# A change to a kernel

A Trainium2 kernel in raw Bass. Each change is traced through the code before it is run; then its result is given, and at the end why.

## The inputs

From the reference program:

~~~python
kernel_name = 'mk_gnn_ffn_d1_gnn_r8_9b7e7c'
~~~

The reference program's inputs, by name, type and shape:

~~~text
x: float32 [1250, 768]
src: int32 [21250]
dst: int32 [21250]
L0_gnn_W1: float32 [1024, 768]
L0_gnn_att_src1: float32 [8, 128]
L0_gnn_att_dst1: float32 [8, 128]
L0_gnn_b1: float32 [1024]
L0_gnn_W2: float32 [768, 1024]
L0_gnn_att_src2: float32 [1, 768]
L0_gnn_att_dst2: float32 [1, 768]
L0_gnn_b2: float32 [768]
L0_ffn_fc1_w: float32 [384, 768]
L0_ffn_fc1_b: float32 [384]
L0_ffn_fc2_w: float32 [768, 384]
L0_ffn_fc2_b: float32 [768]
L0_ffn_gate_pair: float32 [6, 2, 768]
L0_ffn_atom_in_w: float32 [5, 384, 768]
L0_ffn_atom_in_b: float32 [5, 384]
L0_ffn_atom_out_w: float32 [5, 768, 384]
L0_ffn_atom_out_b: float32 [5, 768]
L0_ffn_balance_bias: float32 [6, 2]
~~~

## The kernel

This version passes the check below. Parts that the changes do not touch are left out, as marked.

~~~python
from contextlib import ExitStack
import concourse.bass as bass
from concourse import mybir
F32 = mybir.dt.float32
F16 = mybir.dt.float16
I32 = mybir.dt.int32
ACT = mybir.ActivationFunctionType
ALU = mybir.AluOpType
RMAX = bass.bass_isa.ReduceOp.max
N, D = 1250, 768
H, C = 8, 128
HC = H * C
FH = 384
NE = 21250
NP = 125
NT = N // NP
NG = NT // 2
GW = 2 * NP
CE = 125
NCH = NE // CE
NS = NCH // 2
NQ = (NS + 1) // 2
RING = 4
KD, KC, KF = D // 128, HC // 128, FH // 128
HALF = D // 2
NCLS, NATOM = 6, 5
SLOPE = 0.2
EPS = 1e-16
LN_EPS = 1e-5
NORM_EPS = 1e-12
FLOOR = -1e29
BANKS3 = [(0, 500), (500, 500), (1000, 250)]
TBANK = [0, 1, 6, 7, 0]
TFREE = [0, -3, -2, -1, 1]
ATOM_SRC = [(0, 3), (0, 4), (1, 3), (1, 4), (2, 3), (2, 4)]
def ds(start, size):
    return bass.ds(start, size)
def alone(engine):
    engine.nop(nofuse=True)
def freed(engine, semaphore, value):
    if not (isinstance(value, int) and value <= 0):
        engine.wait_ge(semaphore, value)
def rounds(engine, stop, body):
    body(0)
    with engine.Fori(1, stop) as i:
        body(i)
def at(hh, k, lag):
    kk = k - lag
    return (kk // NG) % 2, kk % NG, 2 * NG * hh + kk, 2 * hh + kk // NG
def gnn_ffn_kernel(nc, x, src_cols, dst_cols, dst_rows, W1, W1T, as1T, ad1T, b1c, W2, W2T, as2T, ad2T,
                   b2, fc1T, fc1b, fc2T, fc2b, gate_pair, atom_inT, atom_inb, atom_outT, atom_outb,
                   balance, out):
    h1_d = nc.dram_tensor("h1_scratch", (N, HC), F32).ap()
    row_d = nc.dram_tensor("src_logit_rows", (H, 2, N), F32).ap()
    lc_d = nc.dram_tensor("log_count_scratch", (N, N), F32).ap()
    ctx = ExitStack()
    with ctx:
        def sb(name, shape, dt=F32, where=ctx):
            return where.enter_context(nc.sbuf_tensor(name, shape, dt))
        def sem(name):
            return ctx.enter_context(nc.semaphore(name))
        ident = sb("ident", [128, 128])
# ... lines 63 to 65 left out
        watt1 = sb("watt1", [128, KD, 2 * H])
        watt2 = sb("watt2", [128, KC, 2])
        nad1 = sb("nad1", [NP, H, NT])
# ... lines 69 to 81 left out
        atom_w = [sb(f"atom_w{i}", [128, KD * FH], F32, w_ctx) for i in range(2)]
# ... lines 83 to 91 left out
        LC = sb("LC", [NP, NT, N])
        p1 = ExitStack()
        w1_sb = sb("w1_sb", [128, KD, HC], F32, p1)
        xT = [sb(f"xT{p}", [128, KD, NP], F32, p1) for p in range(2)]
        h1st = [sb(f"h1st{p}", [NP, HC], F32, p1) for p in range(2)]
        pad1 = sb("pad1", [128, 308], F32, p1)
        xin = [sb(f"xin{p}", [NP, D], F32, p1) for p in range(2)]
        xn = [sb(f"xn{p}", [NP, D], F32, p1) for p in range(2)]
        rows1 = sb("rows1", [H, 2, N], F32, p1)
        iota16 = sb("iota16", [CE, N], F16, p1)
        srci = sb("srci", [CE, NCH], I32, p1)
        dsti = sb("dsti", [CE, NCH], I32, p1)
        srcf = sb("srcf", [CE, NCH + 2], F32, p1)
        dstf = sb("dstf", [CE, NCH + 2], F32, p1)
        dsr = sb("dsr", [NS, 2 * CE], I32, p1)
        ohs = [sb(f"ohs{a}", [CE, N], F16, p1) for a in range(RING)]
# ... lines 108 to 126 left out
        PT = [sb(f"PT{s}", [NP, NT, GW], F32, p3) for s in range(2)]
# ... lines 128 to 130 left out
        L = [sb(f"L{r}", [NP, N], F32, p3) for r in range(4)]
# ... lines 132 to 149 left out
        gp = sb("gp", [NCLS, 2, D], F32, tok_ctx)
# ... lines 151 to 163 left out
        bo = sb("bo", [NCLS, 2, D], F32, p4)
# ... lines 165 to 174 left out
        atom_b = sb("atom_b", [128, NATOM * KF], F32, p4)
# ... lines 176 to 178 left out
        bal = sb("bal", [NCLS, 2], F32, p4)
# ... lines 180 to 186 left out
        bank = [ctx.enter_context(nc.psum_tensor(f"bank{b}", [128, 512], F32)) for b in range(8)]
        consts_made = sem("consts_made")
        att_in, w1n_in, w1_in, w2n_in, w2_in = (sem(n) for n in ("att_in", "w1n_in", "w1_in", "w2n_in", "w2_in"))
        ffn_in, bias_in, edges_in = sem("ffn_in"), sem("bias_in"), sem("edges_in")
        wattp, watt_done = sem("wattp"), sem("watt_done")
        x_in = [sem(f"x_in{p}") for p in range(2)]
        stat_step, rstd_ready, xn_ready, xt_full, xT_ready = (
            sem(n) for n in ("stat_step", "rstd_ready", "xn_ready", "xt_full", "xT_ready"))
        logit_full, logit_done, h1_full, h1_out = (sem(n) for n in ("logit_full", "logit_done", "h1_full", "h1_out"))
        h1_stored = [sem(f"h1_stored{p}") for p in range(2)]
        rows_stored = sem("rows_stored")
        span_step, span_max, spans_ready = sem("span_step"), sem("span_max"), sem("spans_ready")
        oh_ready = [sem(f"oh_ready{a}") for a in range(RING)]
        oh_used = [sem(f"oh_used{a}") for a in range(RING)]
        cnt_full, ln_done, lc_done, lc_stored = (sem(n) for n in ("cnt_full", "ln_done", "lc_done", "lc_stored"))
        head_in = [sem(f"head_in{q}") for q in range(2)]
        asb_in = [sem(f"asb_in{q}") for q in range(2)]
        nadh_done, stt_done, max_done, nm_ready = (sem(n) for n in ("nadh_done", "stt_done", "max_done", "nm_ready"))
# ... lines 205 to 207 left out
        tile_ready, h2_full, h2a_done, h2b_done = (sem(n) for n in ("tile_ready", "h2_full", "h2a_done", "h2b_done"))
# ... lines 209 to 221 left out
        atom_in_sem = [sem(f"atom_in_sem{i}") for i in range(3)]
        atom_used, cls_in, hid_done = sem("atom_used"), sem("cls_in"), sem("hid_done")
# ... lines 224 to 230 left out
        def _(sp):
            def load_x(p, t):
                sp.dma_start(xin[p][:, :], x[ds(t * NP, NP), :]).then_inc(x_in[p], 16)
            def store_h1(p, i):
                sp.wait_ge(h1_out, 2 * i + (p + 1))
                sp.dma_start(h1_d[ds((2 * i + p) * NP, NP), :], h1st[p][:, :]).then_inc(h1_stored[p], 16)
            def store_lc(p, i):
                sp.wait_ge(lc_done, 2 * i + (p + 1))
                sp.dma_start(lc_d[ds((2 * i + p) * NP, NP), :], LC[:, ds(2 * i + p, 1), :]
                             .rearrange("p t n -> p (t n)")).then_inc(lc_stored, 16)
# ... lines 241 to 253 left out
            with sp.Fori(0, NG - 1) as i:
                for p in range(2):
                    sp.wait_ge(xn_ready, 2 * i + (p + 1))
                    load_x(p, 2 * i + p + 2)
                    store_lc(p, i + 1)
                    store_h1(p, i)
            sp.wait_ge(logit_done, NT)
            sp.dma_start(row_d, rows1[:, :, :]).then_inc(rows_stored, 16)
            def load_features(q, h):
                sp.dma_start(h1s[q][:, :, :], h1_d[:, ds(h * C, C)].rearrange("(s p) c -> p s c", p=NP)
                             ).then_inc(head_in[q], 16)
            def load_logits(q, h):
                row = row_d[ds(h, 1), :, :].rearrange("a b n -> a (b n)")
                sp.dma_start(asb[q][:, :, :].rearrange("p b n -> p (b n)"), row.to_broadcast([NP, 2 * N])
                             ).then_inc(asb_in[q], 16)
# ... lines 269 to 274 left out
            for p in range(2):
                sp.wait_ge(h1_stored[p], 16 * NG)
            for q in range(2):
                load_features(q, q)
# ... lines 279 to 289 left out
            sp.wait_ge(lc_stored, 16 * NT)
            def lc_load(i):
                for j in range(2):
                    if i > 0:
                        sp.wait_ge(max5, 2 * i + j - 1)
                    t = 2 * i + j
                    sp.dma_start(LCt[j][:, :], lc_d[t * NP:(t + 1) * NP, :]).then_inc(lct_in[j], 16)
            def out_store(i):
                for j in range(2):
                    first = NCLS if i == j == 0 else 0
                    t = 2 * i + j
                    sp.wait_ge(out_done[j], i + 1)
                    sp.dma_start(out[t * NP + first:(t + 1) * NP, :], ost[j][first:NP, :]
                                 ).then_inc(out_stored[j], 16)
            lc_load(0)
            sp.dma_start(fc1_sb[:, :, :], fc1T.rearrange("(k p) n -> p k n", p=128)).then_inc(ffn_in, 16)
            sp.dma_start(fc2_sb[:, :, :], fc2T.rearrange("(k p) n -> p k n", p=128)).then_inc(ffn_in, 16)
            sp.dma_start(fc2b_sb[:, :], fc2b.to_broadcast([NP, D])).then_inc(bias_in, 16)
            sp.wait_ge(h2_full, NT)
            sp.dma_start(b2_sb[:, :], b2.to_broadcast([NP, D])).then_inc(bias_in, 16)
            lc_load(1)
            lc_load(2)
            for i in range(3, NG):
                lc_load(i)
                out_store(i - 3)
            for i in range(NG - 3, NG - 1):
                out_store(i)
            sp.wait_ge(cls_done, 1)
            sp.dma_start(out[0:NCLS, :], tok_x[:, :]).then_inc(cls_stored, 16)
            out_store(NG - 1)
            for j in range(2):
                sp.wait_ge(out_stored[j], 16 * NG)
            sp.wait_ge(cls_stored, 16)
        @block.gpsimd
        def _(pool):
            pool.memset(ident[:, :], 0.0).then_inc(consts_made, 1)
            pool.wait_ge(consts_made, 1)
            pool.affine_select(out=ident[:, :], in_=ident[:, :], compare_op=ALU.not_equal, fill=1.0,
# ... lines 328 to 330 left out
            pool.iota(iota16[:, :], pattern=[[1, N]], base=0, channel_multiplier=0,
                      allow_small_or_imprecise_dtypes=True).then_inc(consts_made, 1)
            pool.iota(tlo[:, :], pattern=[[NP, NT]], base=0, channel_multiplier=0,
                      allow_small_or_imprecise_dtypes=True).then_inc(consts_made, 1)
            pool.iota(cidx[:, 0:1], pattern=[[0, 1]], base=NS, channel_multiplier=-1,
                      allow_small_or_imprecise_dtypes=True).then_inc(consts_made, 1)
            pool.iota(cidx[:, 1:2], pattern=[[0, 1]], base=1, channel_multiplier=1,
                      allow_small_or_imprecise_dtypes=True).then_inc(consts_made, 1)
            pool.memset(powers[:, 0:1], -0.5).then_inc(powers_set, 1)
            pool.memset(powers[:, 1:4], 0.5).then_inc(powers_set, 1)
            def rstd_of(p, i):
                pool.wait_ge(stat_step, 3 * (2 * i + p) + 3)
                pool.tensor_tensor(rstd[p][:, :], var[p][:, :], powers[:, 0:1], ALU.pow).then_inc(rstd_ready, 1)
# ... lines 344 to 351 left out
            def load_x5(i, j):
                t = 2 * i + j
                pool.dma_start(x5[j][:, :], x[t * NP:(t + 1) * NP, :]).then_inc(x5_in[j], 16)
# ... lines 355 to 371 left out
            for j in range(2):
                load_x5(0, j)
            pool.wait_ge(bias_in, 16 * 4)
            add_biases(0)
            pool.wait_ge(gate_step, 5)
            pool.tensor_tensor(sr[:, :], sq[:, :], powers[0:NCLS, 1:4], ALU.pow).then_inc(gate_root, 1)
            for i in range(1, NG):
                add_biases(i)
        @block.scalar
        def _(act):
            act.wait_ge(edges_in, 48)
            act.dma_start(w1n_sb[:, :, :], W1.rearrange("(h c) d -> c h d", c=C)).then_inc(w1n_in, 16)
            act.dma_start(w1_sb[:, :, :], W1T.rearrange("(k p) n -> p k n", p=128)).then_inc(w1_in, 16)
            act.dma_start(b1_sb[:, :], b1c).then_inc(bias_in, 16)
            act.dma_start(fc1b_sb[:, :], fc1b).then_inc(bias_in, 16)
            def rows_turned(p, i):
                act.wait_ge(xt_full, 2 * i + (p + 1))
                freed(act, h1_full, 2 * i + (p - 1))
                act.copy(xT[p][:, 0:4, :], bank[3][:, 0:4 * NP].rearrange("p (k n) -> p k n", k=4))
                act.copy(xT[p][:, 4:6, :], bank[4][:, 0:2 * NP].rearrange("p (k n) -> p k n", k=2)
                         ).then_inc(xT_ready, 1)
            def log_counts(p, i):
                act.wait_ge(cnt_full, 2 * i + (p + 1))
                for b, (c0, w) in enumerate(BANKS3):
                    last = act.activation(LC[:, ds(2 * i + p, 1), c0:c0 + w].rearrange("p t n -> p (t n)"),
                                          bank[b][0:NP, 0:w], ACT.Ln, bias=tiny[:, 0:1], scale=2.0)
                last.then_inc(ln_done, 1)
            def features_out(p, i):
                act.wait_ge(h1_full, 2 * i + (p + 1))
                freed(act, h1_stored[p], 16 * i)
                for half in range(2):
                    c = act.copy(h1st[p][:, half * 512:(half + 1) * 512], bank[6 + half][0:NP, :])
                c.then_inc(h1_out, 1)
            def tile_out(i):
                for p in range(2):
                    rows_turned(p, i)
                    log_counts(p, i + 1)
                    features_out(p, i)
# ... lines 410 to 415 left out
            for p in range(2):
                features_out(p, NG - 1)
            def exp(hh, k, first=False, last=False):
                if last:
                    return
                q, g, n, h = at(hh, k, 0)
                act.wait_ge(nm_ready, n + 1)
                for j in range(2):
                    r, t = (2 * k + j) % 4, 2 * g + j
                    e = act.activation(L[r][:, :], L[r][:, :], ACT.Exp, bias=nm[q][:, t:t + 1], scale=1.0,
                                       accum_out=den[q][:, t:t + 1])
                e.then_inc(exp_done, 1)
            def evac(hh, k, first=False, last=False):
                lag = 1
                if (first and k < lag) or (last and k - lag >= 2 * NG):
                    return
                q, g, n, h = at(hh, k, lag)
                for b in range(5):
                    act.wait_ge(tb_full, NG * n + b + 1)
                    if b == 0 and not (first and k - lag < 2):
                        act.wait_ge(agg_done, n + -1)
                    act.copy(PT[(k - lag) % 2][:, 2 * b:2 * b + 2, :],
                             bank[TBANK[b]][0:NP, 0:2 * GW].rearrange("p (s n) -> p s n", s=2)
                             ).then_inc(tb_evac, 1)
            def rdb_copy(hh, k, first=False, last=False):
                lag = 2
                if (first and k < lag) or (last and k - lag >= 2 * NG):
                    return
                q, g, n, h = at(hh, k, lag)
                act.wait_ge(rdb_full, n + 1)
                if not (first and k - lag < 2):
                    act.wait_ge(mul_done, n + -1)
                i = (k - lag) % 2
                act.copy(rdb[i][:, :], bank[4 + i][:, 0:GW]).then_inc(rdb_ready, 1)
            def relu(hh, k, first=False, last=False):
                lag = 4
                if (first and k < lag) or (last and k - lag >= 2 * NG):
                    return
                q, g, n, h = at(hh, k, lag)
                act.wait_ge(mul_done, n + 1)
                act.activation(hT[:, ds(h, 1), g * GW:(g + 1) * GW].rearrange("c h n -> c (h n)"),
                               tmp[(k - lag) % 2][:, :], ACT.Relu, bias=b1_sb[:, ds(h, 1)], scale=1.0
                               ).then_inc(relu_done, 1)
            def step(hh, k, **at_end):
                evac(hh, k, **at_end)
                rdb_copy(hh, k, **at_end)
                exp(hh, k, **at_end)
                relu(hh, k, **at_end)
            act.wait_ge(bias_in, 16 * 2)
            for p in range(2):
                act.wait_ge(h1_stored[p], 16 * NG)
            for k in range(2 * NG):
                step(0, k, first=True)
            with act.Fori(1, H // 2) as hh:
                for k in range(2 * NG):
                    step(hh, k)
            for k in range(2 * NG, 2 * NG + 4):
# ... lines 473 to 477 left out
            def tile_of_hT(p, i):
                freed(act, h2_full, 2 * i + (p - 1))
                act.copy(h1Tt[p][:, :, :], hT[:, :, ds((2 * i + p) * NP, NP)]).then_inc(tile_ready, 1)
            def h2_out(p, i):
                act.wait_ge(h2_full, 2 * i + (p + 1))
                act.copy(h2[:, ds(2 * i + p, 1), 0:HALF].rearrange("p t n -> p (t n)"),
                         bank[2 * p][0:NP, 0:HALF]).then_inc(h2a_done, 1)
            tile_of_hT(0, 0)
            tile_of_hT(1, 0)
            with act.Fori(0, NG - 1) as i:
                for p in range(2):
                    h2_out(p, i)
                    tile_of_hT(p, i + 1)
            atoms = [(atom_inT, a) for a in range(NATOM)] + [(atom_outT, a) for a in range(NATOM)]
            def load_atom(s):
                which, a = atoms[s]
                if s >= 3:
                    act.wait_ge(atom_used, s - 2)
                act.dma_start(atom_w[s % 3][:, :].rearrange("p (k n) -> p k n", k=KD if s < NATOM else KF),
                              which[a].rearrange("(k p) n -> p k n", p=128)).then_inc(atom_in_sem[s % 3], 16)
            def exp_5(i):
                act.wait_ge(nm5_ready, i + 1)
                for j in range(2):
                    e = act.activation(L5[j][:, :], L5[j][:, :], ACT.Exp, bias=nm5[:, j:j + 1], scale=1.0,
                                       accum_out=den5[:, j:j + 1])
                e.then_inc(exp5, 1)
            def evac_5(i, first=False):
                for b in range(5):
                    act.wait_ge(t5_full, 5 * i + b + 1)
                    if b == 0 and not first:
                        act.wait_ge(agg5, 2 * i)
                    act.copy(PT5[:, 2 * b:2 * b + 2, :],
                             bank[b % 2][0:NP, 0:2 * GW].rearrange("p (s n) -> p s n", s=2)).then_inc(t5_evac, 1)
            def ffn_5(i, tokens=False):
                for c in range(3):
                    act.wait_ge(y_full, 3 * i + c + 1)
                    act.copy(yT[:, 2 * c:2 * c + 2, :, :], bank[(c + 1) % 2][:, 0:2 * GW]
                             .rearrange("p (k j n) -> p k j n", k=2, j=2)).then_inc(y_evac, 1)
                if tokens:
                    act.wait_ge(y_evac, 3)
                    act.copy(tokT[:, :, :], yT[:, :, 0, 0:NCLS]).then_inc(tokT_done, 1)
                act.wait_ge(hid_full, i + 1)
                for m in range(KF):
                    g = act.activation(gT[:, m, :], bank[6 + m // 2][:, (m % 2) * GW:(m % 2 + 1) * GW], ACT.Gelu,
                                       bias=fc1b_sb[:, m:m + 1], scale=1.0)
                g.then_inc(gelu_done, 1)
            def hidden_of_atoms(group, atoms_from, atoms_to):
                for a in range(atoms_from, atoms_to):
                    for m in range(KF):
                        c = HALF + (a * KF + m) * 8
                        g = act.activation(hid[:, a * KF + m, :], bank[7][:, c:c + NCLS], ACT.Gelu,
                                           bias=atom_b[:, a * KF + m:a * KF + m + 1], scale=1.0)
                    g.then_inc(hid_done, 1)
            act.dma_start(atom_b[:, :], atom_inb).then_inc(cls_in, 16)
            exp_5(0)
            for p in range(2):
                h2_out(p, NG - 1)
            act.wait_ge(h2_full, NT)
            for s in range(3):
                load_atom(s)
            act.dma_start(gp[:, :, :], gate_pair).then_inc(cls_in, 16)
            act.dma_start(bal[:, :], balance).then_inc(cls_in, 16)
            for r, rows in enumerate(([r for _, r in ATOM_SRC], [l for l, _ in ATOM_SRC])):
                for n in range(0, NCLS):
                    act.dma_start(bo[n:n + 1, r, :], atom_outb[rows[n]:rows[n] + 1, :]).then_inc(cls_in, 16)
            evac_5(0, first=True)
            exp_5(1)
            evac_5(1)
            ffn_5(0, tokens=True)
            act.wait_ge(cls_in, 16 * 15)
            hidden_of_atoms(0, 0, 3)
            for s in range(3, 6):
                load_atom(s)
            exp_5(2)
            evac_5(2)
            ffn_5(1)
            hidden_of_atoms(1, 3, NATOM)
            act.wait_ge(gate_step, 12)
            act.activation(lg[2][:, :], lg[1][:, :], ACT.Exp).then_inc(gate_exp, 1)
            for s in range(6, 8):
                load_atom(s)
            exp_5(3)
            evac_5(3)
            ffn_5(2)
            exp_5(4)
            evac_5(4)
            for s in range(8, 10):
                load_atom(s)
            ffn_5(3)
            ffn_5(4)
        @block.tensor
        def _(pe):
            def clear(begin):
                for b, (c0, w) in enumerate(BANKS3):
                    mm = pe.matmul(bank[b][0:NP, 0:w], zeros16[:, 0:NP], iota16[:, c0:c0 + w],
                                   start=begin, stop=not begin, skip_group_check=True)
                return mm
            def count_edges(p, i):
                count = pe.value_load(spans[0:1, ds(2 * i + (NT + p), 1)], min_val=1, max_val=NQ)
                before = pe.value_load(spans[0:1, ds(2 * i + (2 * NT + p), 1)], min_val=0, max_val=NQ * NT)
                freed(pe, ln_done, 2 * i + p)
                clear(True)
                with pe.Fori(0, count) as c:
                    for a in range(RING):
                        pe.wait_ge(oh_ready[a], before + c + 1)
                        for b, (c0, w) in enumerate(BANKS3):
                            mm = pe.matmul(bank[b][0:NP, 0:w], ohd[a][:, :], ohs[a][:, c0:c0 + w],
                                           start=False, stop=False, skip_group_check=True)
                        mm.then_inc(oh_used[a], 1)
                clear(False).then_inc(cnt_full, 1)
            pe.wait_ge(consts_made, 5)
            pe.wait_ge(spans_ready, 1)
# ... lines 590 to 600 left out
            def turn(p, i):
                pe.wait_ge(xn_ready, 2 * i + (p + 1))
                freed(pe, xT_ready, 2 * i + p)
                for k in range(KD):
                    b, c = (3, k) if k < 4 else (4, k - 4)
                    mm = pe.transpose(bank[b][:, c * NP:(c + 1) * NP], xn[p][:, k * 128:(k + 1) * 128],
                                      ident[0:NP, 0:NP])
                mm.then_inc(xt_full, 1)
            def logit_products(p, i):
                pe.wait_ge(xT_ready, 2 * i + (p + 1))
                freed(pe, logit_done, 2 * i + p)
                for k in range(KD):
                    pe.matmul(bank[5][0:H, 0:NP], watt1[:, k, 0:H], xT[p][:, k, :],
                              start=(k == 0), stop=(k == KD - 1))
                for k in range(KD):
                    mm = pe.matmul(bank[5][0:NP, 128:128 + H], xT[p][:, k, :], watt1[:, k, H:2 * H],
                                   start=(k == 0), stop=(k == KD - 1))
                mm.then_inc(logit_full, 1)
            def products(p, i):
                freed(pe, h1_out, 2 * i + p)
                for half in range(2):
                    for k in range(KD):
                        mm = pe.matmul(bank[6 + half][0:NP, :], xT[p][:, k, :],
                                       w1_sb[:, k, half * 512:(half + 1) * 512],
                                       start=(k == 0), stop=(k == KD - 1))
                mm.then_inc(h1_full, 1)
            def tile_products(i):
                for p in range(2):
                    turn(p, i)
                    count_edges(p, i + 1)
                    logit_products(p, i)
                    products(p, i)
            rounds(pe, NG - 1, tile_products)
            pe.wait_ge(w2n_in, 16)
            pe.wait_ge(ln_done, NT)
            for c in range(KC):
                for k in range(KD):
                    mm = pe.matmul(bank[0][:, 2 * c:2 * c + 2], w2n_sb[:, k, c * 128:(c + 1) * 128],
                                   att2[:, :, k], start=(k == 0), stop=(k == KD - 1))
            mm.then_inc(wattp, 1)
            for p in range(2):
                turn(p, NG - 1)
                logit_products(p, NG - 1)
            for p in range(2):
                products(p, NG - 1)
            def turn_bank(hh, k, b, first=False, last=False):
                lag = 1
                if (first and k < lag) or (last and k - lag >= 2 * NG):
                    return
                q, g, n, h = at(hh, k, lag)
                if b == 0:
                    pe.wait_ge(exp_done, n + 1)
                if not (first and k == lag and b < 4):
                    pe.wait_ge(tb_evac, NG * n + TFREE[b])
                for s in range(2):
                    for j in range(2):
                        mm = pe.transpose(bank[TBANK[b]][0:NP, (2 * s + j) * NP:(2 * s + j + 1) * NP],
                                          L[(2 * (k - lag) + j) % 4][:, (2 * b + s) * NP:(2 * b + s + 1) * NP],
                                          ident[0:NP, 0:NP])
                mm.then_inc(tb_full, 1)
            def aggregate(hh, k, b, first=False, last=False):
                lag = 2
                if (first and k < lag) or (last and k - lag >= 2 * NG):
# ... lines 664 to 674 left out
                if b == 4:
                    mm.then_inc(agg_done, 1)
            def spread(hh, k, first=False, last=False):
                lag = 2
                if (first and k < lag) or (last and k - lag >= 2 * NG):
# ... lines 680 to 690 left out
            def step(hh, k, **at_end):
                for b in range(4):
                    turn_bank(hh, k, b, **at_end)
                spread(hh, k, **at_end)
                aggregate(hh, k, 0, **at_end)
                turn_bank(hh, k, 4, **at_end)
                for b in range(1, 5):
                    aggregate(hh, k, b, **at_end)
            pe.wait_ge(watt_done, 3)
            pe.wait_ge(h1_out, NT)
            for k in range(2 * NG):
                step(0, k, first=True)
# ... lines 703 to 711 left out
            def second_features(p, i):
                pe.wait_ge(tile_ready, 2 * i + (p + 1))
                freed(pe, h2a_done, 2 * i + (p - 1))
                freed(pe, h2b_done, 2 * i + (p - 1))
                for b, (c0, w) in enumerate(((0, HALF), (HALF, HALF + 2))):
                    for k in range(KC):
                        mm = pe.matmul(bank[2 * p + b][0:NP, 0:w], h1Tt[p][:, k, :], w2_sb[:, k, c0:c0 + w],
                                       start=(k == 0), stop=(k == KC - 1))
                mm.then_inc(h2_full, 1)
            def spread_logits(p, i):
                pe.wait_ge(h2b_done, 2 * i + (p + 1))
                freed(pe, row_out, 2 * i + (p - 1))
                pe.matmul(bank[4 + p][0:NP, 0:NP], as2c[p][:, 0:1].to_broadcast([NP, NP]), ident[0:NP, 0:NP],
                          start=True, stop=True).then_inc(row_full, 1)
# ... lines 726 to 757 left out
            def aggregate_5(i, j):
                if j == 0:
                    pe.wait_ge(t5_evac, 5 * i + 5)
                freed(pe, x2_done[j], i)
                for b in range(2):
                    for s in range(NT):
                        mm = pe.matmul(bank[2 + 2 * j + b][0:NP, 0:HALF], PT5[:, s, j * NP:(j + 1) * NP],
                                       h2[:, s, b * HALF:(b + 1) * HALF], start=(s == 0), stop=(s == NT - 1))
                mm.then_inc(agg5, 1)
# ... lines 767 to 800 left out
            def ffn_down(i, j):
                if j == 0:
                    pe.wait_ge(gelu_done, i + 1)
                    if i < 2:
                        pe.wait_ge(hid_done, (3, NATOM)[i])
                else:
                    pe.wait_ge(out_done[0], i + 1)
                for b in range(2):
                    for m in range(KF):
                        mm = pe.matmul(bank[6 + b][0:NP, 0:HALF], gT[:, m, j * NP:(j + 1) * NP],
                                       fc2_sb[:, m, b * HALF:(b + 1) * HALF], start=(m == 0), stop=(m == KF - 1))
                mm.then_inc(ffn_full, 1)
# ... lines 813 to 848 left out
        def _(dve):
# ... lines 850 to 853 left out
            dve.wait_ge(consts_made, 8)
            dve.tensor_scalar(a1[:, :], tlo[:, :], cmax[:, 0:1], None, ALU.is_le).then_inc(span_step, 1)
            dve.tensor_scalar(a2[:, :], tlo[:, :], float(NP - 1), cmin[:, 0:1], ALU.add, ALU.is_ge
                              ).then_inc(span_step, 1)
            dve.wait_ge(span_step, 4)
            dve.tensor_tensor(a3[:, :], a1[:, :], a2[:, :], ALU.mult).then_inc(span_step, 1)
            dve.wait_ge(span_step, 5)
            dve.tensor_scalar(vv[:, 0:NT], a3[:, :], cidx[:, 0:1], None, ALU.mult).then_inc(span_step, 1)
            dve.tensor_scalar(vv[:, NT:2 * NT], a3[:, :], cidx[:, 1:2], None, ALU.mult).then_inc(span_step, 1)
            dve.memset(srcf[:, NCH:NCH + 2], -1.0)
            dve.memset(dstf[:, NCH:NCH + 2], -1.0)
# ... lines 865 to 868 left out
            dve.wait_ge(span_max, 1)
            dve.tensor_scalar(sp0[:, 0:NT], vr[0:1, 0:NT], -1.0, float(NS), ALU.mult, ALU.add).then_inc(span_step, 1)
            dve.wait_ge(span_step, 9)
            dve.tensor_scalar(sp0[:, 0:NT], sp0[:, 0:NT], float(NS - 1), None, ALU.min).then_inc(span_step, 1)
            dve.wait_ge(span_step, 10)
            dve.tensor_tensor(hi0[:, :], vr[0:1, NT:2 * NT], sp0[:, 0:NT], ALU.subtract).then_inc(span_step, 1)
            dve.wait_ge(span_step, 11)
            dve.tensor_scalar(hi0[:, :], hi0[:, :], 1.0, 0.5, ALU.max, ALU.mult).then_inc(span_step, 1)
            dve.wait_ge(span_step, 12)
            dve.tensor_scalar(hi0[:, :], hi0[:, :], 0.25, None, ALU.add).then_inc(span_step, 1)
            dve.wait_ge(span_step, 13)
            dve.tensor_scalar(hi0[:, :], hi0[:, :], 2.0 ** 23, None, ALU.add).then_inc(span_step, 1)
            dve.wait_ge(span_step, 14)
            dve.tensor_scalar(sp0[:, NT:2 * NT], hi0[:, :], -2.0 ** 23, None, ALU.add).then_inc(span_step, 1)
            dve.memset(sp0[:, 2 * NT:2 * NT + 1], 0.0).then_inc(span_step, 1)
            for t in range(1, NT):
# ... lines 885 to 889 left out
            def one_hots(p, i):
                start = dve.value_load(spans[0:1, ds(2 * i + p, 1)], min_val=0, max_val=NS - 1)
                count = dve.value_load(spans[0:1, ds(2 * i + (NT + p), 1)], min_val=1, max_val=NQ)
                before = dve.value_load(spans[0:1, ds(2 * i + (2 * NT + p), 1)], min_val=0, max_val=NQ * NT)
                with dve.Fori(0, count) as c:
                    pair = (start + 2 * c).with_bounds(min_val=0, max_val=NS - 1)
                    for a in range(RING):
                        dve.wait_ge(oh_used[a], before + c + 1)
                        dve.tensor_scalar(ohs[a][:, :], iota16[:, :], srcf[:, ds(2 * pair + a, 1)], None,
                                          ALU.is_equal)
                        dve.tensor_scalar(ohd[a][:, :], iota16[:, ds((2 * i + p) * NP, NP)],
                                          dstf[:, ds(2 * pair + a, 1)], None, ALU.is_equal
                                          ).then_inc(oh_ready[a], 1)
            def mend(p, i):
                dve.wait_ge(ln_done, 2 * i + (p + 1))
                v = LC[:, ds(2 * i + p, 1), :].rearrange("p t n -> p (t n)")
                dve.scalar_tensor_tensor(v, v, 1e30, v, ALU.mult, ALU.min).then_inc(lc_done, 1)
            def statistics(p, i):
                t = 2 * i + p
                dve.wait_ge(x_in[p], 16 * (i + 1))
                for b in range(2):
                    s = dve.bn_stats(stats[p][:, b, :], xin[p][:, b * HALF:(b + 1) * HALF])
                s.then_inc(stat_step, 1)
                dve.wait_ge(stat_step, 3 * t + 1)
                alone(dve)
                dve.bn_aggr(mv[p][:, :], stats[p][:, :, :]).then_inc(stat_step, 1)
                dve.wait_ge(stat_step, 3 * t + 2)
                dve.tensor_scalar(var[p][:, :], mv[p][:, 1:2], LN_EPS, None, ALU.add).then_inc(stat_step, 1)
            def normalise(p, i):
                t = 2 * i + p
                dve.wait_ge(rstd_ready, t + 1)
                freed(dve, xt_full, t - 1)
                dve.tensor_scalar(xn[p][:, :], xin[p][:, :], mv[p][:, 0:1], rstd[p][:, 0:1],
                                  ALU.subtract, ALU.mult).then_inc(xn_ready, 1)
            def logits_out(p, i):
                t = 2 * i + p
                dve.wait_ge(logit_full, t + 1)
                dve.tensor_copy(rows1[:, 0, ds(t * NP, NP)], bank[5][0:H, 0:NP])
                dve.tensor_scalar(rows1[:, 1, ds(t * NP, NP)], bank[5][0:H, 0:NP], SLOPE, None, ALU.mult)
                dve.tensor_scalar(nad1[:, :, ds(t, 1)].rearrange("p h t -> p (h t)"), bank[5][0:NP, 128:128 + H],
                                  SLOPE - 1.0, None, ALU.mult).then_inc(logit_done, 1)
            dve.wait_ge(spans_ready, 1)
            for p in range(2):
                one_hots(p, 0)
            statistics(0, 0)
            normalise(0, 0)
            for p in range(2):
# ... lines 937 to 940 left out
            def features(i):
                for p in range(2):
                    one_hots(p, i + 1)
                    statistics(1 - p, i + p)
                    normalise(1 - p, i + p)
                    mend(p, i + 1)
                    logits_out(p, i)
# ... lines 948 to 951 left out
            both = bank[0][:, 0:2 * KC].rearrange("p (k c) -> p k c", k=KC)
            dve.tensor_copy(watt2[:, :, :], both).then_inc(watt_done, 1)
            dve.tensor_copy(w2_sb[:, :, D:D + 2], both).then_inc(watt_done, 1)
            for p in range(2):
                logits_out(p, NG - 1)
            dve.wait_ge(lc_done, NT)
            dve.wait_ge(rows_stored, 16)
            def logits(hh, k, first=False, last=False):
                if last:
                    return
                q, g, n, h = at(hh, k, 0)
                if g == 0:
                    dve.wait_ge(asb_in[q], 16 * (hh + 1))
                    dve.tensor_copy(nadh[q][:, :], nad1[:, ds(h, 1), :].rearrange("p h t -> p (h t)")
                                    ).then_inc(nadh_done, 1)
                    dve.wait_ge(nadh_done, h + 1)
                for j in range(2):
                    r, t = (2 * k + j) % 4, 2 * g + j
                    if not (first and k < 2):
                        dve.wait_ge(tb_full, NG * n + -NG)
                    dve.scalar_tensor_tensor(L[r][:, :], asb[q][:, 1, :], nadh[q][:, t:t + 1], asb[q][:, 0, :],
                                             ALU.add, ALU.max).then_inc(stt_done, 1)
                for j in range(2):
                    r, t = (2 * k + j) % 4, 2 * g + j
                    dve.wait_ge(stt_done, 2 * n + (j + 1))
                    alone(dve)
                    dve.tensor_tensor_reduce(out=L[r][:, :], in0=L[r][:, :], in1=LC[:, t, :], scale=1.0,
                                             scalar=-3e38, op0=ALU.add, op1=ALU.max,
                                             accum_out=mx[q][:, t:t + 1]).then_inc(max_done, 1)
                dve.wait_ge(max_done, 2 * n + 2)
                dve.tensor_scalar(nm[q][:, 2 * g:2 * g + 2], mx[q][:, 2 * g:2 * g + 2], FLOOR, -1.0,
                                  ALU.max, ALU.mult).then_inc(nm_ready, 1)
            def reciprocals(hh, k, first=False, last=False):
                lag = 1
                if (first and k < lag) or (last and k - lag >= 2 * NG):
                    return
                q, g, n, h = at(hh, k, lag)
                dve.wait_ge(exp_done, n + 1)
                dve.tensor_scalar(dn[q][:, 2 * g:2 * g + 2], den[q][:, 2 * g:2 * g + 2], EPS, None, ALU.add
                                  ).then_inc(dn_done, 1)
                dve.wait_ge(dn_done, n + 1)
                dve.reciprocal(rden[q][:, 2 * g:2 * g + 2], dn[q][:, 2 * g:2 * g + 2]).then_inc(rden_ready, 1)
            def multiply(hh, k, first=False, last=False):
                lag = 3
                if (first and k < lag) or (last and k - lag >= 2 * NG):
                    return
                q, g, n, h = at(hh, k, lag)
                dve.wait_ge(agg_done, n + 1)
                dve.wait_ge(rdb_ready, n + 1)
                if not (first and k - lag < 2):
                    dve.wait_ge(relu_done, n + -1)
                i = (k - lag) % 2
                dve.tensor_tensor(tmp[i][:, :], bank[2 + i][:, 0:GW], rdb[i][:, :], ALU.mult).then_inc(mul_done, 1)
            def step(hh, k, **at_end):
                logits(hh, k, **at_end)
                reciprocals(hh, k, **at_end)
                multiply(hh, k, **at_end)
# ... lines 1009 to 1016 left out
            def h2_out(p, i):
                t = 2 * i + p
                dve.wait_ge(h2_full, t + 1)
                last = bank[2 * p + 1]
                dve.tensor_copy(as2c[p][:, :], last[0:NP, HALF:HALF + 1])
                dve.tensor_scalar(nad2[:, ds(t, 1)], last[0:NP, HALF + 1:HALF + 2], SLOPE - 1.0, None, ALU.mult)
                dve.tensor_copy(h2[:, ds(t, 1), HALF:D].rearrange("p t n -> p (t n)"), last[0:NP, 0:HALF]
                                ).then_inc(h2b_done, 1)
            def row_of(source, t, start, width):
                dve.wait_ge(row_full, t + 1)
                dve.tensor_copy(asb2[:, 0, ds(start, width)], source[0:NP, 0:width])
                dve.tensor_scalar(asb2[:, 1, ds(start, width)], source[0:NP, 0:width], SLOPE, None, ALU.mult
                                  ).then_inc(row_out, 1)
            def tile_row(p, i):
                row_of(bank[4 + p], 2 * i + p, (2 * i + p) * NP, NP)
# ... lines 1032 to 1041 left out
            def reciprocals_5(i):
                dve.wait_ge(exp5, i + 1)
                dve.tensor_scalar(dn5[:, :], den5[:, :], EPS, None, ALU.add).then_inc(dn5_done, 1)
                dve.wait_ge(dn5_done, i + 1)
                dve.reciprocal(rden5[:, :], dn5[:, :]).then_inc(rden5_done, 1)
# ... lines 1047 to 1088 left out
            def out_5(i, j, first=False):
                dve.wait_ge(ffn_full, 2 * i + (j + 1))
                dve.wait_ge(x2f_done[j], i + 1)
                if not first:
                    dve.wait_ge(out_stored[j], 16 * i)
                for b in range(2):
                    c = slice(b * HALF, (b + 1) * HALF)
                    s = dve.tensor_tensor(ost[j][:, c], bank[6 + b][0:NP, 0:HALF], x2f[j][:, c], ALU.add)
                s.then_inc(out_done[j], 1)
            steps = [0]
            def link(ins):
                steps[0] += 1
                ins.then_inc(gate_step, 1)
                dve.wait_ge(gate_step, steps[0])
            def save_tokens():
                dve.wait_ge(y_ready, 1)
                dve.tensor_copy(tok_y[:, :], y5[0][0:NCLS, :])
                dve.tensor_copy(tok_x[:, :], x2[0][0:NCLS, :]).then_inc(tok_saved, 1)
# ... lines 1107 to 1123 left out
            def gate_weights():
                dve.wait_ge(gate_exp, 1)
                link(dve.tensor_reduce(g1[1][:, :], lg[2][:, :], mybir.AxisListType.X, ALU.add))
                link(dve.reciprocal(g1[2][:, :], g1[1][:, :]))
                link(dve.tensor_scalar(lg[3][:, :], lg[2][:, :], g1[2][:, 0:1], None, ALU.mult))
                link(dve.tensor_tensor(g1[3][:, :], lg[3][:, 1:2], lg[3][:, 0:1], ALU.is_gt))
                link(dve.tensor_scalar(g1[4][:, :], g1[3][:, :], -1.0, 1.0, ALU.mult, ALU.add))
                link(dve.tensor_tensor(g1[5][:, :], g1[3][:, :], lg[3][:, 1:2], ALU.mult))
                link(dve.tensor_tensor(g1[0][:, :], g1[4][:, :], lg[3][:, 0:1], ALU.mult))
            def pick_hidden():
                dve.wait_ge(pick_zero, 1)
                dve.wait_ge(hid_done, NATOM)
                for n, (l, r) in enumerate(ATOM_SRC):
                    for a_from, a_to in ((l, r), (r, l)):
                        dve.tensor_copy(pick[:, a_to, :, n], hid[:, a_from * KF:(a_from + 1) * KF, n]
                                        ).then_inc(pick_done, 1)
            def add_route(r, used, weight):
                dve.wait_ge(atom_used, used)
                for b in range(2):
                    c = slice(b * HALF, (b + 1) * HALF)
                    s = dve.tensor_tensor(cw[:, r, c], bank[6 + b][0:NCLS, 0:HALF], bo[:, r, c], ALU.add)
                s.then_inc(cand_read, 1)
                dve.wait_ge(cand_read, 2 - r)
                return dve.scalar_tensor_tensor(tok_x[:, :], cw[:, r, :], weight[:, 0:1], tok_x[:, :],
                                                ALU.mult, ALU.add)
# ... lines 1149 to 1184 left out
def kernel(**inputs):
# ... lines 1186 to 1218 left out
    for name, value in fed.items():
        value = np.ascontiguousarray(value)
        arrays[f"in_{name}"] = value
        args.append(nc.dram_tensor(f"in_{name}", value.shape, mybir.dt.from_np(value.dtype), kind="ExternalInput").ap())
    out = nc.dram_tensor("out_0", (N, D), F32, kind="ExternalOutput").ap()
# ... lines 1224 to 1227 left out
~~~

## The check

Each version is built for the chip and then run in the instruction-level simulator with its race detector on. The run must end, and the outputs must be finite and agree with the reference within bounds. A version can fail by a data race, a semaphore race, a deadlock, NaN or inf, wrong values, a read of memory that it has not written, or a refusal by the build. The simulator fills memory that was never written with NaN and refuses most reads of bytes that still belong to an earlier tile.

## Change 1, to the kernel above

~~~diff
--- before.py
+++ after.py
@@ -98,6 +98,7 @@
         xin = [sb(f"xin{p}", [NP, D], F32, p1) for p in range(2)]
         xn = [sb(f"xn{p}", [NP, D], F32, p1) for p in range(2)]
         rows1 = sb("rows1", [H, 2, N], F32, p1)
+        tile_rows = [sb(f"tile_rows{p}", [2 * H, NP], F32, p1) for p in range(2)]
         iota16 = sb("iota16", [CE, N], F16, p1)
         srci = sb("srci", [CE, NCH], I32, p1)
         dsti = sb("dsti", [CE, NCH], I32, p1)
@@ -192,7 +193,8 @@
         x_in = [sem(f"x_in{p}") for p in range(2)]
         stat_step, rstd_ready, xn_ready, xt_full, xT_ready = (
             sem(n) for n in ("stat_step", "rstd_ready", "xn_ready", "xt_full", "xT_ready"))
-        logit_full, logit_done, h1_full, h1_out = (sem(n) for n in ("logit_full", "logit_done", "h1_full", "h1_out"))
+        logit_full, logit_rows, column_full, logit_done, h1_full, h1_out = (
+            sem(n) for n in ("logit_full", "logit_rows", "column_full", "logit_done", "h1_full", "h1_out"))
         h1_stored = [sem(f"h1_stored{p}") for p in range(2)]
         rows_stored = sem("rows_stored")
         span_step, span_max, spans_ready = sem("span_step"), sem("span_max"), sem("spans_ready")
@@ -257,7 +259,7 @@
                     load_x(p, 2 * i + p + 2)
                     store_lc(p, i + 1)
                     store_h1(p, i)
-            sp.wait_ge(logit_done, NT)
+            sp.wait_ge(logit_rows, NT)
             sp.dma_start(row_d, rows1[:, :, :]).then_inc(rows_stored, 16)
             def load_features(q, h):
                 sp.dma_start(h1s[q][:, :, :], h1_d[:, ds(h * C, C)].rearrange("(s p) c -> p s c", p=NP)
@@ -301,19 +303,41 @@
                     sp.wait_ge(out_done[j], i + 1)
                     sp.dma_start(out[t * NP + first:(t + 1) * NP, :], ost[j][first:NP, :]
                                  ).then_inc(out_stored[j], 16)
+            atoms = [(atom_inT, a) for a in range(NATOM)] + [(atom_outT, a) for a in range(NATOM)]
+            def load_atom(s):
+                which, a = atoms[s]
+                if s >= 3:
+                    sp.wait_ge(atom_used, s - 2)
+                sp.dma_start(atom_w[s % 3][:, :].rearrange("p (k n) -> p k n", k=KD if s < NATOM else KF),
+                             which[a].rearrange("(k p) n -> p k n", p=128)).then_inc(atom_in_sem[s % 3], 16)
             lc_load(0)
+            sp.dma_start(atom_b[:, :], atom_inb).then_inc(cls_in, 16)
             sp.dma_start(fc1_sb[:, :, :], fc1T.rearrange("(k p) n -> p k n", p=128)).then_inc(ffn_in, 16)
             sp.dma_start(fc2_sb[:, :, :], fc2T.rearrange("(k p) n -> p k n", p=128)).then_inc(ffn_in, 16)
             sp.dma_start(fc2b_sb[:, :], fc2b.to_broadcast([NP, D])).then_inc(bias_in, 16)
+            lc_load(1)
             sp.wait_ge(h2_full, NT)
             sp.dma_start(b2_sb[:, :], b2.to_broadcast([NP, D])).then_inc(bias_in, 16)
-            lc_load(1)
+            for s in range(3):
+                load_atom(s)
+            sp.dma_start(gp[:, :, :], gate_pair).then_inc(cls_in, 16)
+            sp.dma_start(bal[:, :], balance).then_inc(cls_in, 16)
+            for r, rows in enumerate(([r for _, r in ATOM_SRC], [l for l, _ in ATOM_SRC])):
+                for n in range(0, NCLS):
+                    sp.dma_start(bo[n:n + 1, r, :], atom_outb[rows[n]:rows[n] + 1, :]).then_inc(cls_in, 16)
             lc_load(2)
-            for i in range(3, NG):
-                lc_load(i)
-                out_store(i - 3)
-            for i in range(NG - 3, NG - 1):
-                out_store(i)
+            for s in range(3, 6):
+                load_atom(s)
+            lc_load(3)
+            out_store(0)
+            for s in range(6, 8):
+                load_atom(s)
+            lc_load(4)
+            out_store(1)
+            for s in range(8, 10):
+                load_atom(s)
+            out_store(2)
+            out_store(3)
             sp.wait_ge(cls_done, 1)
             sp.dma_start(out[0:NCLS, :], tok_x[:, :]).then_inc(cls_stored, 16)
             out_store(NG - 1)
@@ -452,6 +476,10 @@
                 if (first and k < lag) or (last and k - lag >= 2 * NG):
                     return
                 q, g, n, h = at(hh, k, lag)
+                if first and k == lag:
+                    act.wait_ge(bias_in, 16 * 2)
+                    for p in range(2):
+                        act.wait_ge(h1_stored[p], 16 * NG)
                 act.wait_ge(mul_done, n + 1)
                 act.activation(hT[:, ds(h, 1), g * GW:(g + 1) * GW].rearrange("c h n -> c (h n)"),
                                tmp[(k - lag) % 2][:, :], ACT.Relu, bias=b1_sb[:, ds(h, 1)], scale=1.0
@@ -461,9 +489,6 @@
                 rdb_copy(hh, k, **at_end)
                 exp(hh, k, **at_end)
                 relu(hh, k, **at_end)
-            act.wait_ge(bias_in, 16 * 2)
-            for p in range(2):
-                act.wait_ge(h1_stored[p], 16 * NG)
             for k in range(2 * NG):
                 step(0, k, first=True)
             with act.Fori(1, H // 2) as hh:
@@ -488,13 +513,6 @@
                 for p in range(2):
                     h2_out(p, i)
                     tile_of_hT(p, i + 1)
-            atoms = [(atom_inT, a) for a in range(NATOM)] + [(atom_outT, a) for a in range(NATOM)]
-            def load_atom(s):
-                which, a = atoms[s]
-                if s >= 3:
-                    act.wait_ge(atom_used, s - 2)
-                act.dma_start(atom_w[s % 3][:, :].rearrange("p (k n) -> p k n", k=KD if s < NATOM else KF),
-                              which[a].rearrange("(k p) n -> p k n", p=128)).then_inc(atom_in_sem[s % 3], 16)
             def exp_5(i):
                 act.wait_ge(nm5_ready, i + 1)
                 for j in range(2):
@@ -528,41 +546,26 @@
                         g = act.activation(hid[:, a * KF + m, :], bank[7][:, c:c + NCLS], ACT.Gelu,
                                            bias=atom_b[:, a * KF + m:a * KF + m + 1], scale=1.0)
                     g.then_inc(hid_done, 1)
-            act.dma_start(atom_b[:, :], atom_inb).then_inc(cls_in, 16)
             exp_5(0)
             for p in range(2):
                 h2_out(p, NG - 1)
-            act.wait_ge(h2_full, NT)
-            for s in range(3):
-                load_atom(s)
-            act.dma_start(gp[:, :, :], gate_pair).then_inc(cls_in, 16)
-            act.dma_start(bal[:, :], balance).then_inc(cls_in, 16)
-            for r, rows in enumerate(([r for _, r in ATOM_SRC], [l for l, _ in ATOM_SRC])):
-                for n in range(0, NCLS):
-                    act.dma_start(bo[n:n + 1, r, :], atom_outb[rows[n]:rows[n] + 1, :]).then_inc(cls_in, 16)
             evac_5(0, first=True)
             exp_5(1)
             evac_5(1)
             ffn_5(0, tokens=True)
             act.wait_ge(cls_in, 16 * 15)
             hidden_of_atoms(0, 0, 3)
-            for s in range(3, 6):
-                load_atom(s)
             exp_5(2)
             evac_5(2)
             ffn_5(1)
             hidden_of_atoms(1, 3, NATOM)
             act.wait_ge(gate_step, 12)
             act.activation(lg[2][:, :], lg[1][:, :], ACT.Exp).then_inc(gate_exp, 1)
-            for s in range(6, 8):
-                load_atom(s)
             exp_5(3)
             evac_5(3)
             ffn_5(2)
             exp_5(4)
             evac_5(4)
-            for s in range(8, 10):
-                load_atom(s)
             ffn_5(3)
             ffn_5(4)
         @block.tensor
@@ -610,19 +613,23 @@
                 pe.wait_ge(xT_ready, 2 * i + (p + 1))
                 freed(pe, logit_done, 2 * i + p)
                 for k in range(KD):
-                    pe.matmul(bank[5][0:H, 0:NP], watt1[:, k, 0:H], xT[p][:, k, :],
-                              start=(k == 0), stop=(k == KD - 1))
-                for k in range(KD):
-                    mm = pe.matmul(bank[5][0:NP, 128:128 + H], xT[p][:, k, :], watt1[:, k, H:2 * H],
+                    mm = pe.matmul(bank[5][0:2 * H, 0:NP], watt1[:, k, :], xT[p][:, k, :],
                                    start=(k == 0), stop=(k == KD - 1))
                 mm.then_inc(logit_full, 1)
-            def products(p, i):
+            def logit_columns(p, i):
+                pe.wait_ge(logit_rows, 2 * i + (p + 1))
+                alone(pe)
+                pe.transpose(bank[5][0:NP, 128:128 + 2 * H], tile_rows[p][:, :], ident[0:2 * H, 0:2 * H]
+                             ).then_inc(column_full, 1)
+            def products(p, i, columns=True):
                 freed(pe, h1_out, 2 * i + p)
                 for half in range(2):
                     for k in range(KD):
                         mm = pe.matmul(bank[6 + half][0:NP, :], xT[p][:, k, :],
                                        w1_sb[:, k, half * 512:(half + 1) * 512],
                                        start=(k == 0), stop=(k == KD - 1))
+                    if half == 0 and columns:
+                        logit_columns(p, i)
                 mm.then_inc(h1_full, 1)
             def tile_products(i):
                 for p in range(2):
@@ -640,9 +647,11 @@
             mm.then_inc(wattp, 1)
             for p in range(2):
                 turn(p, NG - 1)
+                if p == 1:
+                    logit_columns(0, NG - 1)
                 logit_products(p, NG - 1)
-            for p in range(2):
-                products(p, NG - 1)
+            products(0, NG - 1, columns=False)
+            products(1, NG - 1)
             def turn_bank(hh, k, b, first=False, last=False):
                 lag = 1
                 if (first and k < lag) or (last and k - lag >= 2 * NG):
@@ -924,10 +933,14 @@
             def logits_out(p, i):
                 t = 2 * i + p
                 dve.wait_ge(logit_full, t + 1)
+                dve.tensor_copy(tile_rows[p][:, :], bank[5][0:2 * H, 0:NP])
                 dve.tensor_copy(rows1[:, 0, ds(t * NP, NP)], bank[5][0:H, 0:NP])
-                dve.tensor_scalar(rows1[:, 1, ds(t * NP, NP)], bank[5][0:H, 0:NP], SLOPE, None, ALU.mult)
-                dve.tensor_scalar(nad1[:, :, ds(t, 1)].rearrange("p h t -> p (h t)"), bank[5][0:NP, 128:128 + H],
-                                  SLOPE - 1.0, None, ALU.mult).then_inc(logit_done, 1)
+                dve.tensor_scalar(rows1[:, 1, ds(t * NP, NP)], bank[5][0:H, 0:NP], SLOPE, None, ALU.mult
+                                  ).then_inc(logit_rows, 1)
+                dve.wait_ge(column_full, t + 1)
+                dve.tensor_scalar(nad1[:, :, ds(t, 1)].rearrange("p h t -> p (h t)"),
+                                  bank[5][0:NP, 128 + H:128 + 2 * H], SLOPE - 1.0, None, ALU.mult
+                                  ).then_inc(logit_done, 1)
             dve.wait_ge(spans_ready, 1)
             for p in range(2):
                 one_hots(p, 0)
~~~

### Trace

1. The hunks, in order.
   - `tile_rows`: two SBUF buffers [16, 125] F32 in `p1`, after `rows1`.
   - New semaphores `logit_rows` and `column_full`.
   - SP's row store waits on `logit_rows` instead of `logit_done`.
   - SP takes over `load_atom`, `atom_b`, `gp`, `bal` and `bo`. `lc_load(1)` moves ahead of the `h2_full` wait, and the tail loop is unrolled.
   - ACT: the `bias_in`/`h1_stored` waits move into the first `relu`, and its weight DMAs go.
   - PE: one 16-row logit product into bank 5, then `logit_columns` (a transpose into bank 5, columns 128..143) inside `products`. The last two tiles are reordered.
   - DVE: `logits_out` is split in two by `column_full`.

2. Values and shapes. `watt1[:, k, :]` is [128, 16], so `bank[5][0:16, 0:125]` holds source logits in rows 0..7 and destination logits in rows 8..15. The transpose takes `tile_rows[p]` [16, 125] with `ident[0:16, 0:16]` and gives [125, 16]. DVE reads columns 128+8..128+15, which are the destination logits. Byte range in bank 5: 128*4 to 144*4 = 576, inside 2 KiB. PE reads SBUF and writes PSUM, DVE reads PSUM and writes SBUF, and all of it is F32. Legal, and the same numbers as before.

3. Can the transpose disturb the 16-row sums through the bits of bank 5? The Trainium skill (PSUM page) says the first flag clears bits of the bank, not data. The group ended at `k == KD - 1`, and DVE has read its rows before `logit_rows` is incremented. The next group starts with `start=(k == 0)`. Inside `products` the transpose sits between half 0 and half 1 of banks 6 and 7, so no open group shares its bank.

4. Same-bank accesses by PE and DVE. For tile t: DVE waits `logit_full` t+1, reads bank 5 three times, and the third increments `logit_rows`. PE waits `logit_rows` t+1 and transposes. DVE waits `column_full` t+1, reads, and increments `logit_done`. The next `logit_products` has `freed(pe, logit_done, 2 * i + p)`, which is t+1. The two engines alternate. `tile_rows[p]` is rewritten at t+2, after `column_full` t+1. Ordered in both directions.

5. Can the new DVE wait close a cycle in the loop? Take t = 4 (i=2, p=0).
   - PE: `turn`, `count_edges` of tile 6, `logit_products`, then half 0 after `h1_out` ≥ 4, then `logit_rows` ≥ 5.
   - DVE: one-hots of tile 6, statistics and normalise of tile 5, mend of tile 6, then `logits_out`. Mend needs `cnt_full` 7 and ACT's `log_counts`, both ahead of the products.
   - Tile 5's x load is SP's step 3, which follows SP's step 2: `lc_done` ≥ 5 and `h1_out` ≥ 3. Tile 2's products needed DVE's step 2, already past.
   - `h1_out` ≥ 4 needs ACT's output of tile 3, with `h1_stored[1]` ≥ 16, the store of tile 1. Past as well.
   - At t = 0 PE's freed values for `logit_done` and `h1_out` are 0 and no wait is issued for them.
   No cycle appears.

6. The tail, tiles 8 and 9. PE: turn 8, logit product 8, turn 9, `logit_columns(0)`, logit product 9, products 8, products 9 with the transpose of 9. DVE handles tile 8, then tile 9. Turn 9 needs the normalise of tile 9. The printed lines after `watt_done` hold only the logits, so it lies in the earlier left-out lines. The product of 9 waits `logit_done` 9, which DVE gives after `column_full` 9. Products 9 waits `h1_out` 9; ACT's output of tile 8 needs `h1_stored[0]` ≥ 64, tiles 0, 2, 4, 6, stored in SP's loop. `column_full` reaches 10: 8 from the loop and 2 here. SP's wait for `logit_rows` 10 is met before products 9. It ends.

7. The weaker SP wait. At `logit_rows` 10 all of `rows1` is written, so the store is right. But PE may still read `tile_rows[1]` for tile 9 and DVE may still write `nad1`. Could a later SP load land on `tile_rows`? `load_features` follows `h1_stored[p]` ≥ 80, hence `h1_full` 10, which a matmul after the transpose increments. `load_logits` may come earlier; its call site is in left-out lines. The danger exists only if `asb` covers those bytes.

8. Layout, as far as it shows. `w1_sb` 24576 + `xT` 6000 + `h1st` 8192 + `pad1` 1232 = 40000 bytes, exactly an `hT` of 8*1250*4. That fits `hT` lying over those four and `PT` starting at `xin`. Then `tile_rows` starts at 6144+6144+10000 = 22288 past `xin`, and `PT` ends at 20000, so `tile_rows` falls in one of the three lines after `PT`. Whether that is `asb`, `h1s` or a small buffer is left out. `h1s`, `rdb` and `tmp` would all be written after the transpose by their semaphores; only `asb` would race. This stays open and is no visible fault.

9. ACT's removed waits. Before the first `relu`, ACT now writes `L` and `den` (after `nm_ready`), `PT` (after `tb_full`) and `rdb` (after `rdb_full`). PE starts that phase after `h1_out` 10, DVE after `rows_stored`. What `h1_stored` protected is `h1st`, and by step 8's arithmetic the buffer over it is `hT`, written only by `relu`. The waits stand before that write, at k = 4, the first unskipped `relu`. `b1_sb` is read only there. SP's `fc2b` increment of `bias_in` comes after the head loads in program order, so 32 can hardly be reached by a foreign increment; the deciding head waits are partly left out.

10. SP's new order. `lc_load(1)` waits `max5` ≥ 1 and 2, given by the first logits pass, which uses only `lc_load(0)`. It needs the finished rows, so `h2_full` is not held up by SP. `load_atom(0..2)`, `gp`, `bal` and `bo` follow `h2_full` 10, the same guard ACT had. `cls_in` totals 1 + 2 + 12 = 15 DMAs, matching `16 * 15`.

11. Deadlock on `atom_used`.
   - `load_atom(3..5)` need 1..3, produced by the first hidden group. ACT reaches that group after `exp_5(1)`, `evac_5(1)` and `ffn_5(0)`, which need no `lc_load` beyond `lc_load(1)`. `lc_load(3)` waits behind, but it serves `exp_5(3)`, later on ACT.
   - `load_atom(6..7)` need 4 and 5, before ACT's `exp_5(3)`; `lc_load(4)` serves `exp_5(4)`.
   - `load_atom(8..9)` need 6 and 7. The earlier kernel met these on ACT before `ffn_5(3)`, so they do not depend on tile pair 3's output. `out_5(3, j)` waits `out_stored[j]` 48, which is `out_store(2)`, behind `load_atom(9)`, but atoms 5 and 6 are used without it. `out_5(2, j)` needs 32, stores 0 and 1, both ahead of `load_atom(8)`.
   The orders of `out_store` and `lc_load` among themselves are unchanged.

12. `atom_b` is now loaded right after `lc_load(0)`, earlier than on ACT. It is in `p4`; what lay there before is left out. `fc1_sb`, `fc2_sb` and `fc2b_sb` are filled at the same point, but that does not fix the address of `atom_b`. Its reader waits `cls_in` 240.

13. Weighing. No printed line gives a wrong value or a cycle. The riskiest new access is PE's read of `tile_rows[1]` for tile 9 beside SP's `load_logits`, a possible data race that depends on the left-out layout. Next is the earlier `atom_b` load. For `h1s`, the `h1_stored` wait closes the matter, and for `hT` the wait moved into `relu` does. The forecast is a pass, with a data race as the main alternative.

Verdict before the run: it passes the check (chance of passing: 69 in 100).

### Result

The version failed with a data race.

~~~text
RaceCondition: Single-core race (core 0)
READ(nad1) without proper synchronization with prior op WRITE(nad1) which is DVE instruction #536, but this READ is only synchronized with DVE instructions through #535.
Prior Instruction I-4752 : DVE TensorScalarPtr wait:S[column_full]>=10 out=[dt.float32@nad1_set+9:[[80, 125], [10, 8]]] in=[dt.float32@bank5_set+136:[[512, 125], [1, 8]], -0.8] op0=AluOpType.mult reverse0=False op1=AluOpType.bypass reverse1=False apply_transpose=False is_tensor_scalar_addr=False is_scalar_tensor_tensor=False is_tensor_tensor_scan=False negate_second_output=False  update:S[logit_done]++1
Current Instruction I-4756 : DVE TensorCopy wait:S[asb_in0]>=16 out=[dt.float32@nadh0_set:[[10, 125], [1, 10]]] in=[dt.float32@nad1_set:[[80, 125], [1, 10]]]  update:S[nadh_done]++1
~~~

## Trying a fix

The prior write is tile 9's last instruction in `logits_out`: `nad1` column 9, behind `column_full` 10, DVE #536. The current read is `logits` copying head 0 of `nad1` into `nadh[0]`, behind `asb_in[0]` 16. Formerly `rows_stored` proved this write too, since SP stored after `logit_done` 10. The change made SP wait for `logit_rows` 10, which is incremented by the instruction before the write, hence the message's 535. `column_full` only starts the write, and DVE program order does not publish its result. A repair can put `logit_done` 10 before the first head. DVE's own wait beside `rows_stored` does so and keeps SP's earlier row store. The same wait completes the last bank 5 column read before DVE signals anything in the head phase.

~~~diff
--- before.py
+++ after.py
@@ -969,4 +969,5 @@
                 logits_out(p, NG - 1)
             dve.wait_ge(lc_done, NT)
+            dve.wait_ge(logit_done, NT)
             dve.wait_ge(rows_stored, 16)
             def logits(hh, k, first=False, last=False):
~~~

All ten `logit_done` increments precede the new wait in DVE order, and their PE transposes need nothing from the head phase, so it ends and orders every `nad1` write before the head copies. No memory or semaphore is added. Faults that the first stop may have hidden remain possible: an `asb` load over `tile_rows[1]`, or the earlier `atom_b` load over bytes still in use. Both rest on left-out layout; a pass is likelier. Chance of passing: 70 in 100.

The patched version passed the check.

The run confirms that the added `dve.wait_ge(logit_done, NT)` closes the reported race; the patched version was not run on a chip. It cures the fault: the awaited increment belongs to the write itself. Every hunk of the change stays. Neither possible race named in the forecast, both admitted to rest on left-out layout, was reported.

## Why change 1 failed

The deciding rule is that program order on DVE does not protect a read of an earlier DVE write; a wait or an explicit drain must cover it. The Trainium skill's VectorE page says that the drain between DVE operations does not make such a read safe. Before the change, the round trip through SP's row store was that cover.

A chip may be exposed too. The skill reports stale same-engine reads with no semaphore and no DVE operation between. In the printed lines only waits separate the two, and they may already be satisfied when the late transpose releases the write. How often values go wrong is not run.

The trace in hindsight. Step 7 came within a line of the fault. It wrote that "DVE may still write `nad1`", then followed only `tile_rows` against SP's later loads. Its sentence "The danger exists only if `asb` covers those bytes" is false: the `nad1` write was in danger whatever the layout. Step 9 let "DVE after `rows_stored`" stand as sufficient, without asking which DVE instruction `rows_stored` now covers. Step 4 stopped at the PE/DVE handshake on bank 5 and did not look at the next reader of `nad1`.

The printed code showed it: `logit_rows` sits before the `nad1` write, and none of the waits on `lc_done`, `rows_stored` and `asb_in[q]` ahead of the head copy implies that the last `logit_done` has come. For `asb_in[q]` the call of `load_logits` is left out, and the message bears this out.

Step 13 ranked `tile_rows` against `load_logits` first. The patched version keeps `tile_rows`, the place of the last transpose and the row store's `logit_rows` wait, and its check reported no such race. The early `atom_b` load is untouched by the patch and was not reported either. The recounted sums of step 8 (40000 and 22288 bytes) hold.

To carry over. When a DMA's wait is moved to an earlier semaphore, list every later read or write that used that DMA's completion as proof of earlier accesses, including an engine's reads of its own writes. On DVE, a write left outside the new chain must be covered by some other wait or an explicit drain before it is read.
